# A change to a kernel

A Trainium2 kernel in Tile for eight cores. Each change is traced through the code before it is run; then its result is given, and at the end why.

## The inputs

From the reference program:

~~~python
kernel_name = 'mk_adj_resnorm_d1_adj_r2_eda5fe'
~~~

The reference program's inputs, by name, type and shape, before any split over the cores:

~~~text
x: bfloat16 [64, 128, 512]
adj: bfloat16 [64, 128, 128]
L0_gnn_n2e_q_w: bfloat16 [512, 512]
L0_gnn_n2e_q_b: bfloat16 [512]
L0_gnn_n2e_k_w: bfloat16 [512, 512]
L0_gnn_n2e_k_b: bfloat16 [512]
L0_gnn_n2e_v_w: bfloat16 [512, 512]
L0_gnn_n2e_v_b: bfloat16 [512]
L0_gnn_e2n_q_w: bfloat16 [512, 512]
L0_gnn_e2n_q_b: bfloat16 [512]
L0_gnn_e2n_k_w: bfloat16 [512, 512]
L0_gnn_e2n_k_b: bfloat16 [512]
L0_gnn_e2n_v_w: bfloat16 [512, 512]
L0_gnn_e2n_v_b: bfloat16 [512]
L0_gnn_norm1_g: bfloat16 [512]
L0_gnn_norm1_b: bfloat16 [512]
L0_gnn_norm2_g: bfloat16 [512]
L0_gnn_norm2_b: bfloat16 [512]
L0_gnn_norm3_g: bfloat16 [512]
L0_gnn_norm3_b: bfloat16 [512]
L0_gnn_ffn_w1: bfloat16 [2048, 512]
L0_gnn_ffn_b1: bfloat16 [2048]
L0_gnn_ffn_w2: bfloat16 [512, 2048]
L0_gnn_ffn_b2: bfloat16 [512]
~~~

## The kernel

This version passes the check below.

~~~python
from concourse import mybir
import concourse.bass as bass
import concourse.replica_groups as rg
from concourse.libnrt import PhysicalAddress
from concourse.masks import make_identity
BF = mybir.dt.bfloat16
F32 = mybir.dt.float32
ACT = mybir.ActivationFunctionType
OP = mybir.AluOpType
AX = mybir.AxisListType
ADD_MIN = None
NG = 8
P = 128
D = 512
H = 8
EPS = 1e-5
NEG = -1e30
T0 = 4
def input_shard_spec():
    ax = ("core_a", "core_b", "hbm")
    pre = "L0_gnn_"
    spec = {"x": (ax, None, None), "adj": (ax, None, None)}
    for nme in ("e2n_q_w", "e2n_k_w", "e2n_v_w"):
        spec[pre + nme] = (ax[:2], ax[2])
    spec[pre + "ffn_w1"] = (ax, None)
    spec[pre + "ffn_w2"] = (None, ax)
    spec[pre + "ffn_b1"] = (ax,)
    return spec
def kernel(tc, ins, outs):
    nc = tc.nc
    out = outs[0][:]
    W = {k[len("L0_gnn_"):]: v[:] for k, v in ins.items() if k.startswith("L0_gnn_")}
    x, adj = ins["x"][:], ins["adj"][:]
    import contextlib
    es = contextlib.ExitStack()
    with es:
        const = es.enter_context(tc.sbuf_pool(name="const", bufs=1))
        wp = es.enter_context(tc.sbuf_pool(name="wp", bufs=1))
        stg = es.enter_context(tc.sbuf_pool(name="stg", bufs=1))
        act = es.enter_context(tc.sbuf_pool(name="act", bufs=2))
        att = es.enter_context(tc.sbuf_pool(name="att", bufs=2))
        sml = es.enter_context(tc.sbuf_pool(name="sml", bufs=4))
        ps_s = es.enter_context(tc.psum_pool(name="ps_s", bufs=4))
        ps_t = es.enter_context(tc.psum_pool(name="ps_t", bufs=2))
        ps_m = es.enter_context(tc.psum_pool(name="ps_m", bufs=2))
        dram = es.enter_context(tc.tile_pool(name="dram", bufs=1, space=bass.MemoryType.DRAM))
        idb = const.tile([P, P], BF, name="idb")
        make_identity(nc, idb[:])
        warm = const.tile([P, 1], F32, name="warm")
        nc.vector.memset(warm[:], 0.0)
        wz = const.tile([P, D], BF, name="wz")
        nc.vector.memset(wz[:], 0.0)
        epst = const.tile([P, 1], F32, name="epst")
        nc.vector.memset(epst[:], EPS)
        mhalf = const.tile([P, 1], F32, name="mhalf")
        nc.gpsimd.memset(mhalf[:], -0.5)
        xn = const.tile([P, NG, D], BF, name="xn")
        xr = x.rearrange("g p f -> p g f")
        stage = act.tile([P, 16, D], BF, name="stage", tag="hT", bufs=1)
        def wsrc(name):
            return W[name].rearrange("(c p) i -> p c i", p=P)
        rowsA = ["n2e_q_b", "n2e_k_b"]
        rowsB = ["e2n_q_b", "e2n_k_b", "norm1_g", "norm1_b", "norm2_g", "norm2_b"]
        NA, NR = 8, 4 * 6 + 2 + 8
        NB = NR - NA
        vrowA = const.tile([NA, P], BF, name="vrowA")
        vrowB = att.tile([P, 4, P], BF, name="vrowB", tag="bb", bufs=1)[0:NB, 0, :]
        col = {}
        def load_rows(names, t, r0, base, eng):
            for nme in names:
                n = W[nme].shape[0] // P
                eng.dma_start(out=t[r0 - base:r0 - base + n, :], in_=W[nme].rearrange("(c p) -> c p", p=P))
                col[nme] = r0
                r0 += n
        bcn = ["n2e_v_b", "e2n_v_b", "norm2_g", "norm2_b", "ffn_b2", "norm3_g", "norm3_b"]
        bc = {nme: const.tile([P, D], BF, name="bc_" + nme) for nme in bcn}
        def load_bc(nme, eng):
            eng.dma_start(out=bc[nme][:], in_=W[nme].unsqueeze(0).to_broadcast([P, D]))
        xT = [const.tile([P, 4, D], BF, name=f"xT{h}") for h in range(2)]
        wT = {}
        for nme in ["n2e_q_w", "n2e_k_w", "n2e_v_w"]:
            wT[nme] = wp.tile([P, 4, D], BF, name="T_" + nme)
        WE, WF = 768, 2052
        mineE = wp.tile([P, WE], BF, name="mineE")
        mineF = wp.tile([P, WF], BF, name="mineF")
        allE = wp.tile([P, 8, WE], BF, name="allE")
        allF = wp.tile([P, 8, WF], BF, name="allF")
        raw = stage[:, 0:2, :].rearrange("p a (b f) -> p (a b) f", f=256)
        def load_T(dst, src):
            nc.sync.dma_start_transpose(out=dst, in_=src)
        xrows = x.rearrange("g p f -> (g p) f")
        load_rows(rowsA, vrowA, 0, 0, nc.scalar)
        load_rows(rowsB, vrowB, NA, NA, nc.gpsimd)
        adn = const.tile([P, NG, P], BF, name="adn")
        sE = stg.tile([P, 3, 256], BF, name="sE")
        load_T(xT[0][:, :, 0:256], xrows[0:256, :])
        load_T(wT["n2e_q_w"][:], W["n2e_q_w"])
        load_T(wT["n2e_k_w"][:], W["n2e_k_w"])
        ar = adj.rearrange("g p f -> p g f")
        nc.scalar.dma_start(out=adn[:, 0:2, :], in_=ar[:, 0:2, :])
        load_rows(["ffn_b1"], vrowB, NR - 2, NA, nc.scalar)
        load_bc("n2e_v_b", nc.sync)
        load_T(wT["n2e_v_w"][:], W["n2e_v_w"])
        load_T(xT[0][:, :, 256:512], xrows[256:512, :])
        nc.sync.dma_start(out=adn[:, 2:8, :], in_=ar[:, 2:8, :])
        load_T(raw, W["ffn_w1"])
        load_T(xT[1][:], xrows[512:1024, :])
        load_T(mineF[:, 1024:2048].rearrange("p (c o) -> p c o", c=2), W["ffn_w2"])
        for k, nme in enumerate(("e2n_k_w", "e2n_v_w", "e2n_q_w")):
            nc.sync.dma_start(out=sE[:, k, :], in_=W[nme])
        nc.sync.dma_start(out=xn[:, 0:4, :], in_=xr[:, 0:4, :])
        load_bc("e2n_v_b", nc.sync)
        PE, DVE, SCA, POOL, SP = (mybir.EngineType.PE, mybir.EngineType.DVE, mybir.EngineType.Activation, mybir.EngineType.Pool,
                                  mybir.EngineType.SP)
        evi = [0]
        def evac(dst, src):
            evi[0] += 1
            if evi[0] % 3 == 0:
                nc.scalar.activation(dst, src, ACT.Copy)
            else:
                nc.vector.tensor_copy(dst, src)
        vcol = const.tile([P, NR], F32, name="vcol")
        vcolb = const.tile([P, NR], BF, name="vcolb")
        def do_vcol(vrow, r0, n):
            pt = ps_t.tile([P, 8, P], BF, name="tp", tag="tp")
            nc.tensor.transpose(pt[:, 0, 0:n], vrow, idb[0:n, 0:n])
            nc.vector.tensor_copy(vcol[:, r0:r0 + n], pt[:, 0, 0:n])
            nc.vector.tensor_copy(vcolb[:, r0:r0 + n], pt[:, 0, 0:n])
        def vc(nme, c):
            k = col[nme] + c
            return vcol[:, k:k + 1]
        def w1_lhs(ic, f):
            return allF[:, f // 2, ic * 256 + (f % 2) * P:ic * 256 + (f % 2) * P + P]
        def w2_rhs(f):
            return allF[:, f // 2, 1024 + (f % 2) * D:1024 + (f % 2) * D + D]
        def k2_lhs(ic, oc):
            return allE[:, 2 * oc + ic // 2, (ic % 2) * 384:(ic % 2) * 384 + P]
        def v2_rhs(ic):
            return allE[:, ic // 2::2, (ic % 2) * 384 + P:(ic % 2) * 384 + 256]
        def q2_lhs(ic, oc):
            return allE[:, 2 * oc + ic // 2, (ic % 2) * 384 + 256:(ic % 2) * 384 + 384]
        def n2e_lhs(nme):
            return lambda ic, oc: wT[nme][:, ic, oc * P:(oc + 1) * P]
        mB = const.tile([P, NG, P], BF, name="mB")
        mBT = const.tile([P, NG, P], BF, name="mBT")
        r3 = const.tile([P, NG, D], BF, name="r3")
        b1r = const.tile([P, 8, 4], BF, name="b1r")
        b1c = const.tile([P, 16], F32, name="b1c")
        k2b = const.tile([P, 4], F32, name="k2b")
        v2b = const.tile([P, D], F32, name="v2b")
        cb2 = const.tile([P, D], BF, name="cb2")
        qT = [act.tile([P, 4, D], BF, name="qT", tag="qT") for h in range(2)]
        kT = [act.tile([P, 4, D], BF, name="kT", tag="kT") for h in range(2)]
        q2T = [act.tile([P, 4, D], BF, name="q2T", tag="q2T") for h in range(2)]
        k2T = [act.tile([P, 4, D], BF, name="k2T", tag="k2T") for h in range(2)]
        n1T = [act.tile([P, 4, D], BF, name="n1T", tag="n1T") for h in range(2)]
        n2T = [act.tile([P, 4, D], BF, name="n2T", tag="n2T") for h in range(2)]
        def do_masks(lo, hi):
            nc.vector.tensor_scalar(out=mB[:, lo:hi, :], in0=adn[:, lo:hi, :], scalar1=0.0, scalar2=NEG, op0=OP.is_le, op1=OP.mult)
            pt = ps_t.tile([P, NG, P], BF, name="tp", tag="tp")
            for g in range(lo, hi):
                nc.tensor.transpose(pt[:, g, :], mB[:, g, :], idb[:])
            nc.vector.tensor_copy(mBT[:, lo:hi, :], pt[:, lo:hi, :])
        def proj_units(dst, wt, src, bias, pr):
            ts = slice(pr * 256, pr * 256 + 256)
            def one(o2):
                pm = ps_m.tile([P, 2, 256], F32, name="mm", tag="mm")
                for k in range(2):
                    for ic in range(4):
                        nc.tensor.matmul(pm[:, k, :], lhsT=wt(ic, o2 * 2 + k), rhs=src[:, ic, ts],
                                         start=(ic == 0), stop=(ic == 3))
                for k in range(2):
                    nc.scalar.activation(dst[:, o2 * 2 + k, ts], pm[:, k, :], ACT.Identity, bias=bias(o2 * 2 + k))
            return [lambda o2=o2: one(o2) for o2 in range(2)]
        def e2n_bias():
            b0 = col["norm1_b"]
            bb = att.tile([P, 4, P], BF, name="bb", tag="bb", bufs=1)
            nc.gpsimd.tensor_copy(out=bb[:], in_=vcolb[:, b0:b0 + 4].unsqueeze(2).to_broadcast([P, 4, P]))
            def keys():
                pm = ps_m.tile([P, D], F32, name="mm", tag="mm")
                for oc in range(4):
                    for ic in range(4):
                        nc.tensor.matmul(pm[:, oc:oc + 1], lhsT=k2_lhs(ic, oc), rhs=vcolb[:, b0 + ic:b0 + ic + 1],
                                         start=(ic == 0), stop=(ic == 3))
                kb = col["e2n_k_b"]
                nc.vector.tensor_tensor(out=k2b[:], in0=pm[:, 0:4], in1=vcol[:, kb:kb + 4], op=OP.add)
            def values():
                pm = ps_m.tile([P, D], F32, name="mm", tag="mm")
                for ic in range(4):
                    nc.tensor.matmul(pm[:], lhsT=bb[:, ic, :], rhs=v2_rhs(ic), start=(ic == 0), stop=(ic == 3))
                nc.vector.tensor_tensor(out=v2b[:], in0=pm[:], in1=bc["e2n_v_b"][:], op=OP.add)
            return [keys, values]
        def e2n_gain(ic):
            kv = allE[:, ic // 2::2, (ic % 2) * 384:(ic % 2) * 384 + 256]
            nc.vector.tensor_scalar(out=kv, in0=kv, scalar1=vc("norm1_g", ic), scalar2=None, op0=OP.mult)
        def prep_E():
            pt = ps_t.tile([P, 8, P], BF, name="tp", tag="tp")
            for j in range(2):
                for k in range(3):
                    nc.tensor.transpose(pt[:, 3 * j + k, :], sE[:, k, j * P:(j + 1) * P], idb[:])
            nc.vector.tensor_copy(mineE[:], pt[:, 0:6, :].rearrange("p a b -> p (a b)"))
        def prep_F():
            b0, kb = col["norm2_b"], col["ffn_b1"]
            pm = ps_m.tile([P, D], F32, name="mm", tag="mm")
            for c in range(2):
                for ic in range(4):
                    nc.tensor.matmul(pm[:, c:c + 1], lhsT=raw[:, ic, c * P:(c + 1) * P],
                                     rhs=vcolb[:, b0 + ic:b0 + ic + 1], start=(ic == 0), stop=(ic == 3))
            b1 = sml.tile([P, 2], F32, name="b1", tag="b1")
            nc.vector.tensor_tensor(out=b1[:], in0=pm[:, 0:2], in1=vcol[:, kb:kb + 2], op=OP.add)
            nc.vector.tensor_copy(mineF[:, 2048:2050], b1[:])
            nc.vector.tensor_tensor(out=mineF[:, 2050:2052], in0=b1[:], in1=mineF[:, 2048:2050], op=OP.subtract)
            for ic in range(4):
                nc.vector.tensor_scalar(out=mineF[:, ic * 256:(ic + 1) * 256], in0=raw[:, ic, :],
                                        scalar1=vc("norm2_g", ic), scalar2=None, op0=OP.mult)
        class Att:
            def __init__(self, kind, g):
                self.kind, self.g = kind, g
                self.normed = False
                self.hf, self.gi = divmod(g, 4)
                self.ts = slice(self.gi * P, (self.gi + 1) * P)
                if kind == 1:
                    self.q, self.k, self.mask, self.wv, self.src = qT[self.hf], kT[self.hf], mBT, (lambda ic: wT["n2e_v_w"][:, ic, :]), xT[self.hf]
                else:
                    self.q, self.k, self.mask, self.wv, self.src = q2T[self.hf], k2T[self.hf], mB, v2_rhs, n1T[self.hf]
            def scores(self):
                self.sc = [ps_s.tile([P, 4, P], F32, name="sc", tag="sc") for _ in range(2)]
                self.nmx = sml.tile([P, H], F32, name="nmx", tag="nmx")
                self.sm = sml.tile([P, H], F32, name="sm", tag="sm")
                for a in range(2):
                    r = slice(64 * a, 64 * a + 64)
                    for c in range(4):
                        nc.tensor.matmul(self.sc[a][:, c, :], lhsT=self.q[r, c, self.ts], rhs=self.k[r, c, self.ts],
                                         start=True, stop=True)
            def maskmax(self, half):
                for c in (2 * half, 2 * half + 1):
                    for a in range(2):
                        h = 2 * c + a
                        nc.vector.tensor_tensor_reduce(out=self.sc[a][:, c, :], in0=self.sc[a][:, c, :],
                                                       in1=self.mask[:, self.g, :], scale=-0.125, scalar=3e38,
                                                       op0=OP.add, op1=OP.min, accum_out=self.nmx[:, h:h + 1])
            def vproj(self, pool, tag, plain=False):
                self.v = att.tile([P, D], BF, name="v", tag="v", bufs=3)
                pm = pool.tile([P, D], F32, name="pv", tag=tag)
                for ic in range(4):
                    nc.tensor.matmul(pm[:], lhsT=self.src[:, ic, self.ts], rhs=self.wv(ic),
                                     start=(ic == 0), stop=(ic == 3))
                self.xvt = xn[:, self.g, :]
                if plain:
                    nc.scalar.activation(self.v[:], pm[:], ACT.Copy)
                    self.xvt = r3[:, self.g, :]
                    nc.gpsimd.tensor_tensor(out=self.xvt, in0=xn[:, self.g, :], in1=bc["n2e_v_b"][:], op=OP.add)
                    return
                vb = bc["n2e_v_b"] if self.kind == 1 else v2b
                nc.vector.tensor_tensor(out=self.v[:], in0=pm[:], in1=vb[:], op=OP.add)
            def exp(self, a):
                if a == 0:
                    self.w = att.tile([P, 2, 4, P], BF, name="w", tag="w")
                for c in range(4):
                    h = 2 * c + a
                    nc.scalar.activation(self.w[:, a, c, :], self.sc[a][:, c, :], ACT.Exp, bias=self.nmx[:, h:h + 1],
                                         scale=-1.0, accum_out=self.sm[:, h:h + 1])
            def wtrans_dma(self):
                self.wt = att.tile([P, 2, 4, P], BF, name="wt", tag="wt")
                nc.sync.dma_start_transpose(out=self.wt[:].rearrange("p a c f -> p (a c) f"),
                                            in_=self.w[:].rearrange("p a c f -> p (a c f)"))
            def wtrans(self):
                self.pt = ps_t.tile([P, 2, 4, P], BF, name="tp", tag="tp")
                for a in range(2):
                    for c in range(4):
                        nc.tensor.transpose(self.pt[:, a, c, :], self.w[:, a, c, :], idb[:])
                self.wt = att.tile([P, 2, 4, P], BF, name="wt", tag="wt")
                nc.vector.tensor_copy(self.wt[:], self.pt[:])
            def recip(self):
                self.rs = sml.tile([P, H], F32, name="rs", tag="rs")
                nc.vector.reciprocal(self.rs[:], self.sm[:])
            def av(self, pool, tag):
                self.pav = pool.tile([P, H, 64], F32, name="av", tag=tag)
                for h in range(H):
                    nc.tensor.matmul(self.pav[:, h, :], lhsT=self.wt[:, h % 2, h // 2, :],
                                     rhs=self.v[:, h * 64:(h + 1) * 64], start=True, stop=True)
            def zmul(self):
                self.z = att.tile([P, D], F32, name="z", tag="z")
                nc.vector.tensor_tensor(out=self.z[:].rearrange("p (h d) -> p h d", h=H), in0=self.pav[:],
                                        in1=self.rs[:].unsqueeze(2).to_broadcast([P, H, 64]), op=OP.mult)
            def resid(self):
                nc.gpsimd.tensor_tensor(out=self.z[:], in0=self.z[:], in1=self.xvt, op=OP.add)
            def bn_stats(self):
                if self.normed:
                    return
                self.st = sml.tile([P, 6], F32, name="st", tag="st")
                nc.vector.bn_stats(self.st[:], self.z[:])
            def bn_aggr(self):
                if self.normed:
                    return
                self.normed = True
                self.mv = sml.tile([P, 2], F32, name="mv", tag="mv")
                self.rstd = sml.tile([P, 1], F32, name="rstd", tag="rstd")
                nc.vector.bn_aggr(self.mv[:], self.st[:])
                nc.gpsimd.tensor_scalar(out=self.rstd[:], in0=self.mv[:, 1:2], scalar1=EPS, scalar2=None, op0=OP.add)
                nc.gpsimd.tensor_tensor(out=self.rstd[:], in0=self.rstd[:], in1=mhalf[:], op=OP.pow)
            def apply(self):
                self.n = att.tile([P, D], BF, name="n1", tag="n1")
                nc.vector.tensor_scalar(out=self.n[:], in0=self.z[:], scalar1=self.mv[:, 0:1], scalar2=self.rstd[:],
                                        op0=OP.subtract, op1=OP.mult)
            def to_T(self, dma):
                dst = (n1T if self.kind == 1 else n2T)[self.hf][:, :, self.ts]
                if dma:
                    nc.sync.dma_start_transpose(out=dst, in_=self.n[:])
                    return
                pt = ps_t.tile([P, 4, P], BF, name="tp", tag="tp")
                for c in range(4):
                    nc.tensor.transpose(pt[:, c, :], self.n[:, c * P:(c + 1) * P], idb[:])
                nc.vector.tensor_copy(dst, pt[:])
            def mk_r3(self):
                if self.kind == 2:
                    g = self.g
                    nc.gpsimd.tensor_tensor(out=r3[:, g, :], in0=self.n[:], in1=bc["norm2_g"][:], op=OP.mult)
                    nc.gpsimd.tensor_tensor(out=r3[:, g, :], in0=r3[:, g, :], in1=cb2[:], op=OP.add)
        def ln_stats_act(z, mv, rstd):
            st = sml.tile([P, 6], F32, name="st", tag="st")
            nc.vector.bn_stats(st[:], z)
            nc.vector.bn_aggr(mv[:], st[:])
            sd = sml.tile([P, 1], F32, name="sd", tag="sd")
            nc.scalar.activation(sd[:], mv[:, 1:2], ACT.Sqrt, bias=epst[:])
            return sd
        def ln_stats(z, mv, rstd):
            st = sml.tile([P, 6], F32, name="st", tag="st")
            nc.vector.bn_stats(st[:], z)
            nc.vector.bn_aggr(mv[:], st[:])
            nc.gpsimd.tensor_scalar(out=rstd[:], in0=mv[:, 1:2], scalar1=EPS, scalar2=None, op0=OP.add)
            nc.gpsimd.tensor_tensor(out=rstd[:], in0=rstd[:], in1=mhalf[:], op=OP.pow)
        def ln(z, dst):
            mv = sml.tile([P, 2], F32, name="mv", tag="mv")
            rstd = sml.tile([P, 1], F32, name="rstd", tag="rstd")
            ln_stats(z, mv, rstd)
            nc.vector.tensor_scalar(out=dst, in0=z, scalar1=mv[:, 0:1], scalar2=rstd[:], op0=OP.subtract, op1=OP.mult)
        def run(units):
            for u in units:
                u()
        fq = []
        def fill(n):
            for _ in range(n):
                if fq:
                    fq.pop(0)()
        order = [(1, g) for g in range(NG)] + [(2, g) for g in range(NG)]
        jobs = [Att(k, g) for k, g in order]
        def J(i):
            return jobs[i] if 0 <= i < len(jobs) else None
        hTs = [None, None]
        def ffn1_units(hf, parts):
            hTs[hf] = act.tile([P, 16, D], BF, name="hT", tag="hT", bufs=1)
            def one(f, lo, hi):
                ts = slice(lo * P, hi * P)
                pool, tag = ((ps_m, "mm"), (ps_t, "tp"))[(f // 2 + hf) % 2]
                pm = pool.tile([P, 256], F32, name="mf", tag=tag)[:, 0:(hi - lo) * P]
                for ic in range(4):
                    nc.tensor.matmul(pm, lhsT=w1_lhs(ic, f), rhs=n2T[hf][:, ic, ts],
                                     start=(ic == 0), stop=(ic == 3))
                nc.scalar.activation(hTs[hf][:, f, ts], pm, ACT.Gelu, bias=b1c[:, f:f + 1])
            return [lambda f=f, lo=lo, hi=hi: one(f, lo, hi) for lo, hi in parts for f in range(16)]
        zf = [None] * NG
        def ffn2_units(g, pool, tag, ident):
            hf, gi = divmod(g, 4)
            st = {}
            def piece(q):
                if q == 0:
                    st["pm"] = pool.tile([P, D], F32, name="y", tag=tag)
                    if ident:
                        nc.tensor.matmul(st["pm"][:], lhsT=idb[:], rhs=r3[:, g, :], start=True, stop=False)
                for f in range(q * 4, q * 4 + 4):
                    nc.tensor.matmul(st["pm"][:], lhsT=hTs[hf][:, f, gi * P:(gi + 1) * P], rhs=w2_rhs(f),
                                     start=(f == 0 and not ident), stop=(f == 15))
                if q == 3 and ident:
                    zf[g] = st["pm"]
                elif q == 3:
                    zf[g] = att.tile([P, D], F32, name="zf", tag="zf", bufs=4)
                    nc.vector.tensor_tensor(out=zf[g][:], in0=st["pm"][:], in1=r3[:, g, :], op=OP.add)
            return [lambda q=q: piece(q) for q in range(4)]
        def slot(t, f1=1, f2=1):
            a, b, c, d = J(t), J(t - 1), J(t - 2), J(t - 3)
            dma = t >= T0
            if not dma:
                if a:
                    a.scores()
                if b:
                    b.exp(0)
                    b.exp(1)
                if a:
                    a.maskmax(0)
                if c:
                    c.av(ps_m, "mm")
                    c.zmul()
                    c.resid()
                if d:
                    d.apply()
                    d.mk_r3()
                if a:
                    a.vproj(ps_m, "mm", True)
                    a.maskmax(1)
                fill(f1)
                if c:
                    c.bn_stats()
                    c.bn_aggr()
                if d:
                    d.to_T(False)
                if b:
                    b.wtrans()
                    b.recip()
                fill(f2)
                return
            pool, tag = ps_t, "tp"
            if a:
                a.scores()
            if b:
                b.exp(0)
                b.exp(1)
                b.wtrans_dma()
            if a:
                a.maskmax(0)
            if d:
                d.bn_stats()
            if a:
                a.vproj(pool, tag)
            if d:
                d.bn_aggr()
            if a:
                a.maskmax(1)
            fill(f1)
            if c:
                c.av(pool, tag)
            if c:
                c.zmul()
                c.resid()
            if d:
                d.apply()
                d.to_T(True)
                d.mk_r3()
            if b:
                b.recip()
            fill(f2)
        def xb(g):
            nc.vector.tensor_tensor(out=xn[:, g, :], in0=xn[:, g, :], in1=bc["norm3_b"][:], op=OP.add)
        def groups(g):
            return [(1, 8, cc.sems[g])] if g < NG - 1 else [(1, 4, cc.sems[g]), (4, 8, cc.sems[NG + 2])]
        class Fin:
            def __init__(self, g):
                self.g = g
            def s1(self):
                g = self.g
                self.mv = sml.tile([P, 2], F32, name="mv", tag="mv")
                self.rstd = sml.tile([P, 1], F32, name="rstd", tag="rstd")
                if g < 7:
                    ln_stats(zf[g][:], self.mv, self.rstd)
                else:
                    self.sd = ln_stats_act(zf[g][:], self.mv, self.rstd)
            def s2(self):
                g = self.g
                n3 = att.tile([P, D], BF, name="n3", tag="n1")
                nc.vector.scalar_tensor_tensor(out=n3[:], in0=zf[g][:], scalar=self.mv[:, 0:1], in1=bc["norm3_g"][:],
                                               op0=OP.subtract, op1=OP.mult)
                if g >= 7:
                    nc.vector.reciprocal(self.rstd[:], self.sd[:])
                self.t = att.tile([P, D], BF, name="t", tag="t")
                nc.vector.scalar_tensor_tensor(out=self.t[:], in0=n3[:], scalar=self.rstd[:], in1=xn[:, g, :],
                                               op0=OP.mult, op1=OP.add)
                self.mv2 = sml.tile([P, 2], F32, name="mv2", tag="mv2")
                self.rstd2 = sml.tile([P, 1], F32, name="rstd2", tag="rstd2")
                if g < 7:
                    ln_stats(self.t[:], self.mv2, self.rstd2)
                else:
                    self.sd2 = ln_stats_act(self.t[:], self.mv2, self.rstd2)
            def s3(self):
                if self.g >= 7:
                    nc.vector.reciprocal(self.rstd2[:], self.sd2[:])
                nc.vector.tensor_scalar(out=r3[:, self.g, :], in0=self.t[:], scalar1=self.mv2[:, 0:1],
                                        scalar2=self.rstd2[:], op0=OP.subtract, op1=OP.mult)
            def s4(self):
                g = self.g
                y = r3[:, g, :]
                for arm in tc.SwitchCoreId([mybir.EngineType.Pool, mybir.EngineType.SP], n=128):
                    lg = arm.logical
                    r = lg % 8
                    base = lg - r
                    root = PhysicalAddress.from_phys(rg.logical_to_physical_core_id(base, arm.node_id_4), node_id=arm.node_id_4)
                    if r == 0:
                        nc.sync.dma_start(out=out[g], in_=y)
                        if g == 0:
                            cc.wait_entry_barrier(synchronizes=[recv[g][:]])
                        dst = out.rearrange("(r g) p f -> r g p f", g=NG)
                        for lo, hi, sem in groups(g):
                            tot = 0
                            for k in range(lo, hi):
                                ph = rg.logical_to_physical_core_id(base + k, arm.node_id_4)
                                tot += bin(rg.get_dma_mask_from_physical(ph, root.phys)).count("1")
                            cc.wait_inc(sem, tot, acquire=[recv[g][lo - 1:hi - 1]])
                            nc.sync.dma_start(out=dst[lo:hi, g], in_=recv[g][lo - 1:hi - 1])
                    else:
                        cc.remote_dma(recv[g][r - 1], y, remote_sem=[sem for lo, hi, sem in groups(g) if lo <= r < hi][0], pid=root.pnc, routing_id=root.rid,
                                      dma_engine_mask=rg.get_dma_mask_from_physical(arm.pa.phys, root.phys))
        recv = [dram.tile([7, P, D], BF, name=f"recv{g}") for g in range(NG)]
        with tc.collective(replica_groups=[list(range(8))], shared_outs=[allE[:], allF[:]] + [r[:] for r in recv],
                           sems=NG + 3) as cc, tc.manual_schedule(engines={PE, DVE, SCA, POOL, SP}):
            def qk(p):
                h, pr = divmod(p, 2)
                return (proj_units(qT[h], n2e_lhs("n2e_q_w"), xT[h], lambda c: vc("n2e_q_b", c), pr)
                        + proj_units(kT[h], n2e_lhs("n2e_k_w"), xT[h], lambda c: vc("n2e_k_b", c), pr))
            def qk2(p):
                h, pr = divmod(p, 2)
                return (proj_units(q2T[h], q2_lhs, xT[h], lambda c: vc("e2n_q_b", c), pr)
                        + proj_units(k2T[h], k2_lhs, n1T[h], lambda c: k2b[:, c:c + 1], pr))
            nc.scalar.activation(warm[:], warm[:], ACT.Exp)
            pw = ps_s.tile([P, D], F32, name="pw", tag="sc")
            for _ in range(8):
                nc.tensor.matmul(pw[:], lhsT=wz[:, 0:P], rhs=wz[:], start=True, stop=True)
            do_vcol(vrowA[:], 0, NA)
            u = qk(0)
            run(u[:2])
            do_masks(0, 2)
            run(u[2:])
            fq += qk(1)
            slot(0, 1, 1)
            do_masks(2, NG)
            prep_E()
            inc = cc.remote_dma_broadcast_einops(allE[:], mineE[:], remote_sem=cc.sems[NG], repeat="R p f -> S p R f")
            cc.wait_inc(cc.sems[NG], inc, acquire=[allE[:]])
            slot(1, 1, 1)
            fq += qk(2)
            do_vcol(vrowB, NA, NB)
            prep_F()
            inc = cc.remote_dma_broadcast_einops(allF[:], mineF[:], remote_sem=cc.sems[NG + 1], repeat="R p f -> S p R f")
            cc.wait_inc(cc.sems[NG + 1], inc, acquire=[allF[:]])
            slot(2, 1, 1)
            nc.sync.dma_start(out=xn[:, 4:8, :], in_=xr[:, 4:8, :])
            nc.sync.dma_start(out=b1r[:], in_=allF[:, :, 2048:2052])
            slot(3, 1, 1)
            fq += e2n_bias() + qk(3) + qk2(0)
            slot(4, 1, 2)
            e2n_gain(0)
            e2n_gain(1)
            load_bc("norm2_g", nc.sync)
            slot(5, 2, 2)
            e2n_gain(2)
            e2n_gain(3)
            nc.vector.tensor_tensor(out=b1c[:].rearrange("p (r c) -> p r c", c=2), in0=b1r[:, :, 0:2],
                                    in1=b1r[:, :, 2:4], op=OP.add)
            for p in range(4):
                if p < 3:
                    fq += qk2(p + 1)
                load_bc(bcn[3 + p], nc.sync)
                slot(6 + 2 * p)
                if p == 1:
                    nc.gpsimd.tensor_tensor(out=cb2[:], in0=bc["norm2_b"][:], in1=bc["ffn_b2"][:], op=OP.add)
                slot(7 + 2 * p)
            slot(14)
            fq += ffn1_units(0, ((0, 2), (2, 4)))
            fill(99)
            for g in range(4):
                xb(g)
                fq += ffn2_units(g, ps_m, "mm", False)
            fin = [Fin(g) for g in range(NG)]
            slot(15, 2, 1)
            slot(16, 4, 0)
            fin[0].s1()
            slot(17, 4, 0)
            fin[0].s2()
            fin[1].s1()
            slot(18, 5, 0)
            fin[0].s3()
            fin[0].s4()
            fin[1].s2()
            hu = ffn1_units(1, ((0, 2), (2, 3), (3, 4)))
            run(hu[:3])
            fin[2].s1()
            fin[1].s3()
            fin[1].s4()
            fin[2].s2()
            fin[3].s1()
            run(hu[3:6])
            fin[2].s3()
            fin[2].s4()
            fin[3].s2()
            run(hu[6:9])
            fin[3].s3()
            fin[3].s4()
            for g in range(4, NG):
                xb(g)
            run(hu[9:32])
            for g in range(4, NG):
                if g == 7:
                    run(hu[32:])
                run(ffn2_units(g, ps_s, "sc", True))
                fin[g].s1()
                fin[g].s2()
                fin[g].s3()
                fin[g].s4()
~~~

## The check

Each version is built for the chip and then run in the instruction-level simulator with its race detector on. The run must end, and the outputs must be finite and agree with the reference within bounds. A version can fail by a data race, a semaphore race, a deadlock, NaN or inf, wrong values, a read of memory that it has not written, or a refusal by the build. The simulator fills memory that was never written with NaN and refuses most reads of bytes that still belong to an earlier tile. Tile gives a tile its slot at its first write; tiles of one tag take their slots in the order in which the code first writes them, while other ready work may be reordered; a deadlock over slots is found when the kernel is built.

## Change 1, to the kernel above

~~~diff
--- before.py
+++ after.py
@@ -15,17 +15,9 @@
 H = 8
 EPS = 1e-5
 NEG = -1e30
-T0 = 4
 def input_shard_spec():
     ax = ("core_a", "core_b", "hbm")
-    pre = "L0_gnn_"
-    spec = {"x": (ax, None, None), "adj": (ax, None, None)}
-    for nme in ("e2n_q_w", "e2n_k_w", "e2n_v_w"):
-        spec[pre + nme] = (ax[:2], ax[2])
-    spec[pre + "ffn_w1"] = (ax, None)
-    spec[pre + "ffn_w2"] = (None, ax)
-    spec[pre + "ffn_b1"] = (ax,)
-    return spec
+    return {"x": (ax, None, None), "adj": (ax, None, None)}
 def kernel(tc, ins, outs):
     nc = tc.nc
     out = outs[0][:]
@@ -36,7 +28,6 @@
     with es:
         const = es.enter_context(tc.sbuf_pool(name="const", bufs=1))
         wp = es.enter_context(tc.sbuf_pool(name="wp", bufs=1))
-        stg = es.enter_context(tc.sbuf_pool(name="stg", bufs=1))
         act = es.enter_context(tc.sbuf_pool(name="act", bufs=2))
         att = es.enter_context(tc.sbuf_pool(name="att", bufs=2))
         sml = es.enter_context(tc.sbuf_pool(name="sml", bufs=4))
@@ -56,12 +47,9 @@
         nc.gpsimd.memset(mhalf[:], -0.5)
         xn = const.tile([P, NG, D], BF, name="xn")
         xr = x.rearrange("g p f -> p g f")
-        stage = act.tile([P, 16, D], BF, name="stage", tag="hT", bufs=1)
-        def wsrc(name):
-            return W[name].rearrange("(c p) i -> p c i", p=P)
         rowsA = ["n2e_q_b", "n2e_k_b"]
-        rowsB = ["e2n_q_b", "e2n_k_b", "norm1_g", "norm1_b", "norm2_g", "norm2_b"]
-        NA, NR = 8, 4 * 6 + 2 + 8
+        rowsB = ["e2n_q_b", "e2n_k_b", "norm1_g", "norm1_b", "norm2_g", "norm2_b", "ffn_b1"]
+        NA, NR = 8, 4 * 6 + 16 + 8
         NB = NR - NA
         vrowA = const.tile([NA, P], BF, name="vrowA")
         vrowB = att.tile([P, 4, P], BF, name="vrowB", tag="bb", bufs=1)[0:NB, 0, :]
@@ -80,45 +68,32 @@
         wT = {}
         for nme in ["n2e_q_w", "n2e_k_w", "n2e_v_w"]:
             wT[nme] = wp.tile([P, 4, D], BF, name="T_" + nme)
-        WE, WF = 768, 2052
-        mineE = wp.tile([P, WE], BF, name="mineE")
-        mineF = wp.tile([P, WF], BF, name="mineF")
-        allE = wp.tile([P, 8, WE], BF, name="allE")
-        allF = wp.tile([P, 8, WF], BF, name="allF")
-        raw = stage[:, 0:2, :].rearrange("p a (b f) -> p (a b) f", f=256)
+        wE = wp.tile([P, 4, 3, D], BF, name="wE")
+        w1T = wp.tile([P, 4, 2048], BF, name="w1T")
+        w2T = wp.tile([P, 16, D], BF, name="w2T")
         def load_T(dst, src):
             nc.sync.dma_start_transpose(out=dst, in_=src)
+        def load_E(k, nme):
+            load_T(wE[:, :, k, :], W[nme])
+        def load_w1(j):
+            load_T(w1T[:, :, j * 256:j * 256 + 256], W["ffn_w1"][j * 256:j * 256 + 256, :])
+        def load_w2(j):
+            load_T(w2T[:, j * 4:j * 4 + 4, :], W["ffn_w2"][:, j * 512:j * 512 + 512])
         xrows = x.rearrange("g p f -> (g p) f")
         load_rows(rowsA, vrowA, 0, 0, nc.scalar)
         load_rows(rowsB, vrowB, NA, NA, nc.gpsimd)
         adn = const.tile([P, NG, P], BF, name="adn")
-        sE = stg.tile([P, 3, 256], BF, name="sE")
         load_T(xT[0][:, :, 0:256], xrows[0:256, :])
         load_T(wT["n2e_q_w"][:], W["n2e_q_w"])
         load_T(wT["n2e_k_w"][:], W["n2e_k_w"])
         ar = adj.rearrange("g p f -> p g f")
         nc.scalar.dma_start(out=adn[:, 0:2, :], in_=ar[:, 0:2, :])
-        load_rows(["ffn_b1"], vrowB, NR - 2, NA, nc.scalar)
         load_bc("n2e_v_b", nc.sync)
         load_T(wT["n2e_v_w"][:], W["n2e_v_w"])
         load_T(xT[0][:, :, 256:512], xrows[256:512, :])
         nc.sync.dma_start(out=adn[:, 2:8, :], in_=ar[:, 2:8, :])
-        load_T(raw, W["ffn_w1"])
-        load_T(xT[1][:], xrows[512:1024, :])
-        load_T(mineF[:, 1024:2048].rearrange("p (c o) -> p c o", c=2), W["ffn_w2"])
-        for k, nme in enumerate(("e2n_k_w", "e2n_v_w", "e2n_q_w")):
-            nc.sync.dma_start(out=sE[:, k, :], in_=W[nme])
-        nc.sync.dma_start(out=xn[:, 0:4, :], in_=xr[:, 0:4, :])
-        load_bc("e2n_v_b", nc.sync)
         PE, DVE, SCA, POOL, SP = (mybir.EngineType.PE, mybir.EngineType.DVE, mybir.EngineType.Activation, mybir.EngineType.Pool,
                                   mybir.EngineType.SP)
-        evi = [0]
-        def evac(dst, src):
-            evi[0] += 1
-            if evi[0] % 3 == 0:
-                nc.scalar.activation(dst, src, ACT.Copy)
-            else:
-                nc.vector.tensor_copy(dst, src)
         vcol = const.tile([P, NR], F32, name="vcol")
         vcolb = const.tile([P, NR], BF, name="vcolb")
         def do_vcol(vrow, r0, n):
@@ -130,22 +105,20 @@
             k = col[nme] + c
             return vcol[:, k:k + 1]
         def w1_lhs(ic, f):
-            return allF[:, f // 2, ic * 256 + (f % 2) * P:ic * 256 + (f % 2) * P + P]
+            return w1T[:, ic, f * P:f * P + P]
         def w2_rhs(f):
-            return allF[:, f // 2, 1024 + (f % 2) * D:1024 + (f % 2) * D + D]
+            return w2T[:, f, :]
         def k2_lhs(ic, oc):
-            return allE[:, 2 * oc + ic // 2, (ic % 2) * 384:(ic % 2) * 384 + P]
+            return wE[:, ic, 0, oc * P:oc * P + P]
         def v2_rhs(ic):
-            return allE[:, ic // 2::2, (ic % 2) * 384 + P:(ic % 2) * 384 + 256]
+            return wE[:, ic, 1, :]
         def q2_lhs(ic, oc):
-            return allE[:, 2 * oc + ic // 2, (ic % 2) * 384 + 256:(ic % 2) * 384 + 384]
+            return wE[:, ic, 2, oc * P:oc * P + P]
         def n2e_lhs(nme):
             return lambda ic, oc: wT[nme][:, ic, oc * P:(oc + 1) * P]
         mB = const.tile([P, NG, P], BF, name="mB")
         mBT = const.tile([P, NG, P], BF, name="mBT")
         r3 = const.tile([P, NG, D], BF, name="r3")
-        b1r = const.tile([P, 8, 4], BF, name="b1r")
-        b1c = const.tile([P, 16], F32, name="b1c")
         k2b = const.tile([P, 4], F32, name="k2b")
         v2b = const.tile([P, D], F32, name="v2b")
         cb2 = const.tile([P, D], BF, name="cb2")
@@ -191,32 +164,15 @@
                 nc.vector.tensor_tensor(out=v2b[:], in0=pm[:], in1=bc["e2n_v_b"][:], op=OP.add)
             return [keys, values]
         def e2n_gain(ic):
-            kv = allE[:, ic // 2::2, (ic % 2) * 384:(ic % 2) * 384 + 256]
+            kv = wE[:, ic, 0:2, :]
             nc.vector.tensor_scalar(out=kv, in0=kv, scalar1=vc("norm1_g", ic), scalar2=None, op0=OP.mult)
-        def prep_E():
-            pt = ps_t.tile([P, 8, P], BF, name="tp", tag="tp")
-            for j in range(2):
-                for k in range(3):
-                    nc.tensor.transpose(pt[:, 3 * j + k, :], sE[:, k, j * P:(j + 1) * P], idb[:])
-            nc.vector.tensor_copy(mineE[:], pt[:, 0:6, :].rearrange("p a b -> p (a b)"))
-        def prep_F():
-            b0, kb = col["norm2_b"], col["ffn_b1"]
-            pm = ps_m.tile([P, D], F32, name="mm", tag="mm")
-            for c in range(2):
-                for ic in range(4):
-                    nc.tensor.matmul(pm[:, c:c + 1], lhsT=raw[:, ic, c * P:(c + 1) * P],
-                                     rhs=vcolb[:, b0 + ic:b0 + ic + 1], start=(ic == 0), stop=(ic == 3))
-            b1 = sml.tile([P, 2], F32, name="b1", tag="b1")
-            nc.vector.tensor_tensor(out=b1[:], in0=pm[:, 0:2], in1=vcol[:, kb:kb + 2], op=OP.add)
-            nc.vector.tensor_copy(mineF[:, 2048:2050], b1[:])
-            nc.vector.tensor_tensor(out=mineF[:, 2050:2052], in0=b1[:], in1=mineF[:, 2048:2050], op=OP.subtract)
-            for ic in range(4):
-                nc.vector.tensor_scalar(out=mineF[:, ic * 256:(ic + 1) * 256], in0=raw[:, ic, :],
-                                        scalar1=vc("norm2_g", ic), scalar2=None, op0=OP.mult)
+        def n2_affine(hf, lo, hi):
+            for c in range(4):
+                t = n2T[hf][:, c, lo * P:hi * P]
+                nc.vector.tensor_scalar(out=t, in0=t, scalar1=vc("norm2_g", c), scalar2=vc("norm2_b", c), op0=OP.mult, op1=OP.add)
         class Att:
             def __init__(self, kind, g):
                 self.kind, self.g = kind, g
-                self.normed = False
                 self.hf, self.gi = divmod(g, 4)
                 self.ts = slice(self.gi * P, (self.gi + 1) * P)
                 if kind == 1:
@@ -239,18 +195,12 @@
                         nc.vector.tensor_tensor_reduce(out=self.sc[a][:, c, :], in0=self.sc[a][:, c, :],
                                                        in1=self.mask[:, self.g, :], scale=-0.125, scalar=3e38,
                                                        op0=OP.add, op1=OP.min, accum_out=self.nmx[:, h:h + 1])
-            def vproj(self, pool, tag, plain=False):
+            def vproj(self, pool, tag):
                 self.v = att.tile([P, D], BF, name="v", tag="v", bufs=3)
                 pm = pool.tile([P, D], F32, name="pv", tag=tag)
                 for ic in range(4):
                     nc.tensor.matmul(pm[:], lhsT=self.src[:, ic, self.ts], rhs=self.wv(ic),
                                      start=(ic == 0), stop=(ic == 3))
-                self.xvt = xn[:, self.g, :]
-                if plain:
-                    nc.scalar.activation(self.v[:], pm[:], ACT.Copy)
-                    self.xvt = r3[:, self.g, :]
-                    nc.gpsimd.tensor_tensor(out=self.xvt, in0=xn[:, self.g, :], in1=bc["n2e_v_b"][:], op=OP.add)
-                    return
                 vb = bc["n2e_v_b"] if self.kind == 1 else v2b
                 nc.vector.tensor_tensor(out=self.v[:], in0=pm[:], in1=vb[:], op=OP.add)
             def exp(self, a):
@@ -260,17 +210,10 @@
                     h = 2 * c + a
                     nc.scalar.activation(self.w[:, a, c, :], self.sc[a][:, c, :], ACT.Exp, bias=self.nmx[:, h:h + 1],
                                          scale=-1.0, accum_out=self.sm[:, h:h + 1])
-            def wtrans_dma(self):
+            def wtrans(self):
                 self.wt = att.tile([P, 2, 4, P], BF, name="wt", tag="wt")
                 nc.sync.dma_start_transpose(out=self.wt[:].rearrange("p a c f -> p (a c) f"),
                                             in_=self.w[:].rearrange("p a c f -> p (a c f)"))
-            def wtrans(self):
-                self.pt = ps_t.tile([P, 2, 4, P], BF, name="tp", tag="tp")
-                for a in range(2):
-                    for c in range(4):
-                        nc.tensor.transpose(self.pt[:, a, c, :], self.w[:, a, c, :], idb[:])
-                self.wt = att.tile([P, 2, 4, P], BF, name="wt", tag="wt")
-                nc.vector.tensor_copy(self.wt[:], self.pt[:])
             def recip(self):
                 self.rs = sml.tile([P, H], F32, name="rs", tag="rs")
                 nc.vector.reciprocal(self.rs[:], self.sm[:])
@@ -284,16 +227,11 @@
                 nc.vector.tensor_tensor(out=self.z[:].rearrange("p (h d) -> p h d", h=H), in0=self.pav[:],
                                         in1=self.rs[:].unsqueeze(2).to_broadcast([P, H, 64]), op=OP.mult)
             def resid(self):
-                nc.gpsimd.tensor_tensor(out=self.z[:], in0=self.z[:], in1=self.xvt, op=OP.add)
+                nc.gpsimd.tensor_tensor(out=self.z[:], in0=self.z[:], in1=xn[:, self.g, :], op=OP.add)
             def bn_stats(self):
-                if self.normed:
-                    return
                 self.st = sml.tile([P, 6], F32, name="st", tag="st")
                 nc.vector.bn_stats(self.st[:], self.z[:])
             def bn_aggr(self):
-                if self.normed:
-                    return
-                self.normed = True
                 self.mv = sml.tile([P, 2], F32, name="mv", tag="mv")
                 self.rstd = sml.tile([P, 1], F32, name="rstd", tag="rstd")
                 nc.vector.bn_aggr(self.mv[:], self.st[:])
@@ -303,15 +241,9 @@
                 self.n = att.tile([P, D], BF, name="n1", tag="n1")
                 nc.vector.tensor_scalar(out=self.n[:], in0=self.z[:], scalar1=self.mv[:, 0:1], scalar2=self.rstd[:],
                                         op0=OP.subtract, op1=OP.mult)
-            def to_T(self, dma):
+            def to_T(self):
                 dst = (n1T if self.kind == 1 else n2T)[self.hf][:, :, self.ts]
-                if dma:
-                    nc.sync.dma_start_transpose(out=dst, in_=self.n[:])
-                    return
-                pt = ps_t.tile([P, 4, P], BF, name="tp", tag="tp")
-                for c in range(4):
-                    nc.tensor.transpose(pt[:, c, :], self.n[:, c * P:(c + 1) * P], idb[:])
-                nc.vector.tensor_copy(dst, pt[:])
+                nc.sync.dma_start_transpose(out=dst, in_=self.n[:])
             def mk_r3(self):
                 if self.kind == 2:
                     g = self.g
@@ -357,7 +289,7 @@
                 for ic in range(4):
                     nc.tensor.matmul(pm, lhsT=w1_lhs(ic, f), rhs=n2T[hf][:, ic, ts],
                                      start=(ic == 0), stop=(ic == 3))
-                nc.scalar.activation(hTs[hf][:, f, ts], pm, ACT.Gelu, bias=b1c[:, f:f + 1])
+                nc.scalar.activation(hTs[hf][:, f, ts], pm, ACT.Gelu, bias=vc("ffn_b1", f))
             return [lambda f=f, lo=lo, hi=hi: one(f, lo, hi) for lo, hi in parts for f in range(16)]
         zf = [None] * NG
         def ffn2_units(g, pool, tag, ident):
@@ -379,43 +311,13 @@
             return [lambda q=q: piece(q) for q in range(4)]
         def slot(t, f1=1, f2=1):
             a, b, c, d = J(t), J(t - 1), J(t - 2), J(t - 3)
-            dma = t >= T0
-            if not dma:
-                if a:
-                    a.scores()
-                if b:
-                    b.exp(0)
-                    b.exp(1)
-                if a:
-                    a.maskmax(0)
-                if c:
-                    c.av(ps_m, "mm")
-                    c.zmul()
-                    c.resid()
-                if d:
-                    d.apply()
-                    d.mk_r3()
-                if a:
-                    a.vproj(ps_m, "mm", True)
-                    a.maskmax(1)
-                fill(f1)
-                if c:
-                    c.bn_stats()
-                    c.bn_aggr()
-                if d:
-                    d.to_T(False)
-                if b:
-                    b.wtrans()
-                    b.recip()
-                fill(f2)
-                return
             pool, tag = ps_t, "tp"
             if a:
                 a.scores()
             if b:
                 b.exp(0)
                 b.exp(1)
-                b.wtrans_dma()
+                b.wtrans()
             if a:
                 a.maskmax(0)
             if d:
@@ -434,7 +336,7 @@
                 c.resid()
             if d:
                 d.apply()
-                d.to_T(True)
+                d.to_T()
                 d.mk_r3()
             if b:
                 b.recip()
@@ -442,7 +344,8 @@
         def xb(g):
             nc.vector.tensor_tensor(out=xn[:, g, :], in0=xn[:, g, :], in1=bc["norm3_b"][:], op=OP.add)
         def groups(g):
-            return [(1, 8, cc.sems[g])] if g < NG - 1 else [(1, 4, cc.sems[g]), (4, 8, cc.sems[NG + 2])]
+            cc = cch[0]
+            return [(1, 8, cc.sems[g])] if g < NG - 1 else [(1, 4, cc.sems[g]), (4, 8, cc.sems[NG])]
         class Fin:
             def __init__(self, g):
                 self.g = g
@@ -478,6 +381,7 @@
             def s4(self):
                 g = self.g
                 y = r3[:, g, :]
+                cc = cch[0]
                 for arm in tc.SwitchCoreId([mybir.EngineType.Pool, mybir.EngineType.SP], n=128):
                     lg = arm.logical
                     r = lg % 8
@@ -499,8 +403,8 @@
                         cc.remote_dma(recv[g][r - 1], y, remote_sem=[sem for lo, hi, sem in groups(g) if lo <= r < hi][0], pid=root.pnc, routing_id=root.rid,
                                       dma_engine_mask=rg.get_dma_mask_from_physical(arm.pa.phys, root.phys))
         recv = [dram.tile([7, P, D], BF, name=f"recv{g}") for g in range(NG)]
-        with tc.collective(replica_groups=[list(range(8))], shared_outs=[allE[:], allF[:]] + [r[:] for r in recv],
-                           sems=NG + 3) as cc, tc.manual_schedule(engines={PE, DVE, SCA, POOL, SP}):
+        cch = []
+        with tc.manual_schedule(engines={PE, DVE, SCA, POOL, SP}):
             def qk(p):
                 h, pr = divmod(p, 2)
                 return (proj_units(qT[h], n2e_lhs("n2e_q_w"), xT[h], lambda c: vc("n2e_q_b", c), pr)
@@ -519,42 +423,51 @@
             do_masks(0, 2)
             run(u[2:])
             fq += qk(1)
-            slot(0, 1, 1)
+            load_T(xT[1][:], xrows[512:1024, :])
+            nc.sync.dma_start(out=xn[:, 0:4, :], in_=xr[:, 0:4, :])
+            slot(0)
             do_masks(2, NG)
-            prep_E()
-            inc = cc.remote_dma_broadcast_einops(allE[:], mineE[:], remote_sem=cc.sems[NG], repeat="R p f -> S p R f")
-            cc.wait_inc(cc.sems[NG], inc, acquire=[allE[:]])
-            slot(1, 1, 1)
+            do_vcol(vrowB, NA, NB)
+            load_E(0, "e2n_k_w")
+            load_bc("e2n_v_b", nc.sync)
+            slot(1)
             fq += qk(2)
-            do_vcol(vrowB, NA, NB)
-            prep_F()
-            inc = cc.remote_dma_broadcast_einops(allF[:], mineF[:], remote_sem=cc.sems[NG + 1], repeat="R p f -> S p R f")
-            cc.wait_inc(cc.sems[NG + 1], inc, acquire=[allF[:]])
-            slot(2, 1, 1)
+            load_E(1, "e2n_v_w")
+            slot(2)
+            load_E(2, "e2n_q_w")
             nc.sync.dma_start(out=xn[:, 4:8, :], in_=xr[:, 4:8, :])
-            nc.sync.dma_start(out=b1r[:], in_=allF[:, :, 2048:2052])
-            slot(3, 1, 1)
+            slot(3)
             fq += e2n_bias() + qk(3) + qk2(0)
+            load_w1(0)
             slot(4, 1, 2)
             e2n_gain(0)
             e2n_gain(1)
-            load_bc("norm2_g", nc.sync)
+            load_w1(1)
             slot(5, 2, 2)
             e2n_gain(2)
             e2n_gain(3)
-            nc.vector.tensor_tensor(out=b1c[:].rearrange("p (r c) -> p r c", c=2), in0=b1r[:, :, 0:2],
-                                    in1=b1r[:, :, 2:4], op=OP.add)
             for p in range(4):
                 if p < 3:
                     fq += qk2(p + 1)
-                load_bc(bcn[3 + p], nc.sync)
+                load_bc(bcn[2 + p], nc.sync)
+                if p < 3:
+                    load_w1(2 + 2 * p)
                 slot(6 + 2 * p)
                 if p == 1:
                     nc.gpsimd.tensor_tensor(out=cb2[:], in0=bc["norm2_b"][:], in1=bc["ffn_b2"][:], op=OP.add)
+                if p < 3:
+                    load_w1(3 + 2 * p)
+                else:
+                    load_bc(bcn[6], nc.sync)
                 slot(7 + 2 * p)
+            n2_affine(0, 0, 2)
             slot(14)
-            fq += ffn1_units(0, ((0, 2), (2, 4)))
-            fill(99)
+            for j in range(4):
+                load_w2(j)
+            u = ffn1_units(0, ((0, 2), (2, 4)))
+            run(u[:12])
+            n2_affine(0, 2, 4)
+            run(u[12:])
             for g in range(4):
                 xb(g)
                 fq += ffn2_units(g, ps_m, "mm", False)
@@ -567,8 +480,13 @@
             fin[1].s1()
             slot(18, 5, 0)
             fin[0].s3()
+            fin[1].s2()
+            n2_affine(1, 0, 2)
+            n2_affine(1, 2, 4)
+        with tc.collective(replica_groups=[list(range(8))], shared_outs=[r[:] for r in recv], sems=NG + 1) as cc, \
+                tc.manual_schedule(engines={PE, DVE, SCA, POOL, SP}):
+            cch.append(cc)
             fin[0].s4()
-            fin[1].s2()
             hu = ffn1_units(1, ((0, 2), (2, 3), (3, 4)))
             run(hu[:3])
             fin[2].s1()
~~~

### Trace

1. Hunks in order.
- `T0` goes. `input_shard_spec` keeps only `x` and `adj`, so the e2n and ffn weights and `ffn_b1` arrive whole.
- The `stg` pool, `stage`, `sE`, `mineE/F`, `allE/F`, `b1r` and `b1c` go. `wE`, `w1T` and `w2T` arrive.
- `rowsB` gains `ffn_b1`, and `NR` becomes 48.
- New `load_E`, `load_w1` and `load_w2` are SP transposes; several early loads leave the preamble.
- The lhs/rhs accessors and `e2n_gain` index the new tiles, and the Gelu bias becomes `vc("ffn_b1", f)`. `prep_E/F` become `n2_affine`.
- `Att` loses the plain value path and the PE transposes. `slot` has only the DMA branch.
- `groups` and `s4` take `cc` from `cch`. The collective opens late, with `NG + 1` semaphores.
- Driver: the loads are spread over slots, `bcn[3 + p]` becomes `bcn[2 + p]`, and `fin[1].s2()` moves ahead of `fin[0].s4()`.

2. Space. Added per partition: wE 4*3*512*2 = 12288, w1T 16384, w2T 16384, in all 45056 bytes. Removed: allE 12288, allF 32832, mineE 1536, mineF 4104, sE 1536, before the small ones, in all 52296. The `hT` slot stays, since `ffn1_units` still uses it. The footprint shrinks.

3. Rows. Does `vrowB` hold 40 rows? `e2n_q_b` and `e2n_k_b` give 8, four norm vectors give 16, and `ffn_b1` gives 2048/128 = 16. The total is 40 = `NB`. Bases run 8, 12, 16, 20, 24, 28, 32, and the last row is 47, so `vc("ffn_b1", 15)` is column 47 of 48. `do_vcol(vrowB, NA, NB)` transposes 40 partitions with `idb[0:40, 0:40]` before slot 1. The tag `bb` has one buffer, and its next tile is written in `e2n_bias()` after slot 3, behind that read. Consistent.

4. Weight layouts. `load_T(wE[:, :, k, :], W[nme])` puts input chunk ic and 512 outputs in `wE[:, ic, k, :]`; `k2_lhs`, `v2_rhs` and `q2_lhs` take k = 0, 1, 2, matching the three `load_E` calls. `e2n_gain` scales `0:2`, keys and values only. For w1, j = 0 is issued before slot 4, j = 1 before slot 5, then 2, 3 at p=0, 4, 5 at p=1, and 6, 7 at p=2: all eight, each with 256 columns. For w2, j = 0..3 fill chunks 4j..4j+3, all sixteen. FFN1 and FFN2 come after these writes in program order.

5. Fill deadlines. `qk(1)` has four units: two in slot 0, two in slot 1, and group 2 is scored in slot 2. `qk(2)` empties in slots 2 and 3, before group 4. The next ten units are two biases, four `qk(3)` and four `qk2(0)`. Slot 4 takes three and slot 5 four, so `qk(3)` ends before slot 6. Slots 6 and 7 finish `qk2(0)` before slot 8. `keys` and `values` both run inside slot 4, before `e2n_gain(0)` changes `wE`, so the biases use ungained weights as intended.

6. Early slots on the DMA path. Slot 1 runs `wtrans` for job 0, and slot 2 runs `av` and `resid` with `xn[:, 0, :]`, loaded before slot 0. `xn[:, 4:8, :]` is loaded before slot 3, and job 4 reaches `resid` in slot 6. Statistics now always come in the following slot, once per job, so losing `normed` skips nothing. All these transposes issue from SP, one stream; the corruption the Trainium skill's DMA page describes needs two streams.

7. FFN input affine. Jobs 8 and 9 write `n2T[0]` columns 0:256 in slots 11 and 12, and `n2_affine(0, 0, 2)` follows slot 13. Jobs 10 and 11 write in slots 13 and 14, and `n2_affine(0, 2, 4)` follows slot 14. Units `u[:12]` belong to part (0, 2), f = 0..11, so they read only affined columns. Jobs 12 to 15 end in slot 18, before both calls for half 1. The operands are an SBUF tensor and two F32 column scalars of one dtype. No objection remains here.

8. Broadcast rows. Which index is loaded at each p, and who reads it? `bcn` is: 0 `n2e_v_b`, 1 `e2n_v_b`, 2 `norm2_g`, 3 `norm2_b`, 4 `ffn_b2`, 5 `norm3_g`, 6 `norm3_b`. With `load_bc(bcn[2 + p], nc.sync)`:
- p=0 loads `norm2_g`;
- p=1 loads `norm2_b`;
- p=2 loads `ffn_b2`;
- p=3 loads `norm3_g`, then `bcn[6]`, `norm3_b`.

The unchanged block is `if p == 1:` with `in0=bc["norm2_b"][:], in1=bc["ffn_b2"][:]`, writing `cb2`. It stands after slot 8. At that point only indices 0 to 3 have been loaded. Before the change `bcn[3 + p]` loaded index 4 at p=1, ahead of this read.

9. Could another line write `bc["ffn_b2"]` earlier? The preamble loads `n2e_v_b`, and the line before slot 1 loads `e2n_v_b`. No memset or other DMA names that tile; its sole write is `load_bc` at p=2, ahead of slot 10. Could scheduling move that write forward? Program order puts the read first, so dependency tracking makes the write follow the read; moving it would also break the manual schedule. The GpSimd add therefore reads 512 BF elements per partition that nothing has written, in a `const` tile without its first write.

10. Consequence if the read were let through. `cb2` feeds `mk_r3` first in slot 11 (job 8). The fill value NaN would reach `r3`, then `zf`, then the output. The refused or flagged object is still the earlier read in `cb2`.

11. Collective. `groups(7)` uses `cc.sems[7]` and `cc.sems[8]` of `NG + 1` = 9, in range. `cch.append(cc)` precedes `fin[0].s4()`, the first use of `cch[0]`. The waits on `allE` and `allF` leave together with their broadcasts, so none is orphaned. `fin[1].s2()` touches only its own `mv`, `t` and zf[1], so its move is harmless.

12. Weighing. The one fault found is certain on every schedule: `cb2` adds `bc["ffn_b2"]` one p-trip before its only load. The likely report is a read of unwritten memory, met about slot 8. NaN in an output is the next possibility, if the read is only noticed by its value; a build refusal, because the tile has no slot at the read, is less likely since the printed lines do not show the builder's behaviour there. The forecast is G.

Verdict before the run: it reads memory that it has not written, or goes out of bounds (chance of passing: 4 in 100).

### Result

The version read memory that it had not written, or went out of bounds.

~~~text
concourse.bass_interp.WorkerFailure: Worker process crashed during simulation: 1 (exit code 1), 2 (exit code 1), 3 (exit code 1), 4 (exit code 1), 5 (exit code 1), 6 (exit code 1), 7 (exit code 1), 8 (exit code 1)
Worker 1 raised RuntimeError: Attempt to read data for sbuf tensor bc_ffn_b2_140 (id: 18) accessed memory that's uninitialized
(The other workers' errors are in this exception's `raised`, and on stderr.)
~~~

## Trying a fix

Steps 8 and 9 found this fault: worker 1's `bc_ffn_b2_140` (id 18) is `bc["ffn_b2"]`, read for `cb2` at p=1 and loaded at p=2. The sum must follow that load and precede slot 11; p=2 does both without another DMA.

~~~diff
--- before.py
+++ after.py
@@ -454,5 +454,5 @@
                     load_w1(2 + 2 * p)
                 slot(6 + 2 * p)
-                if p == 1:
+                if p == 2:
                     nc.gpsimd.tensor_tensor(out=cb2[:], in0=bc["norm2_b"][:], in1=bc["ffn_b2"][:], op=OP.add)
                 if p < 3:
~~~

At p=2 both `norm2_b` and `ffn_b2` have been loaded, and the add runs after slot 10. Job 8 first reads `cb2` in slot 11, so no reader is overtaken. No tile, byte or semaphore is added. `norm2_g` is loaded at p=0, and the norm3 rows precede `xb` and `Fin`. The remaining risk is a fault hidden behind the crash, chiefly in the late collective, which no run has reached yet. Chance of passing: 86 in 100.

The patched version passed the check.

The pass confirms that both operands of `cb2` are written before the add and that the late collective hid no second fault; the patched version was not run on a chip. The patch cures the fault. It adds no load and keeps the change's spread of loads. Loading `ffn_b2` before slot 8 would also serve.

## Why change 1 failed

The deciding rule is the check's own: most reads, this GpSimd add's among them, need an earlier write of those bytes. Before the change, `load_bc(bcn[3 + p], nc.sync)` met it, because `norm2_g` had its own load before slot 5 and the loop stood one name further on.

On a chip (not run) the harm is real by the code. The add would take whatever SBUF held in place of `ffn_b2`; nothing recomputes `cb2` afterwards, and it enters every group's `r3`, which FFN2 adds into the output.

The trace in hindsight. Steps 8 and 9 decided it: the index table for `bcn[2 + p]`, then the search for any earlier write of the tile.

One aside is false. Step 11 says `fin[1].s2()` "touches only its own `mv`, `t` and zf[1]". It also writes `n3`, `mv2` and `rstd2` and reads `rstd`, `bc["norm3_g"]` and `xn[:, 1, :]`. The verdict does not rest on it.

The result settles step 12's open doubt: the build accepted the read, and the simulator stopped at it before any NaN output was reported.

To carry over. When an edit shifts the index of loads spread over a loop, write out which name each trip now loads, and check that every read of each name, at whatever trip of the loop or outside it, still comes after that name's load.
